# A change to a kernel

A Trainium2 kernel in Tile for eight cores. Each change is traced through the code before it is run; then its result is given, and at the end why.

## The reference

~~~python
import numpy as np
import jax
import jax.numpy as jnp
def _softmax(x, axis=-1):
    return jax.nn.softmax(x, axis=axis)
def _gelu(x):
    return jax.nn.gelu(x, approximate=True)
def _silu(x):
    return jax.nn.silu(x)
def _sigmoid(x):
    return jax.nn.sigmoid(x)
def _layernorm(x, axis=-1, eps=1e-05):
    m = jnp.mean(x, axis=axis, keepdims=True)
    v = jnp.var(x, axis=axis, keepdims=True)
    return (x - m) / jnp.sqrt(v + eps)
def _scatter_add(tgt, idx, src, axis=0):
    return tgt.at[idx].add(src)
def _segment_sum(src, seg, n):
    return jax.ops.segment_sum(src, seg, n)
kernel_name = 'mk_prb_d1_jaxref_r4_0c5936'
def setup_float32(seed: int=0):
    np.random.seed(seed)
    _w = jnp.asarray
    def _L0_attn_setup():
        import jax, jax.numpy as jnp
        import numpy as np
        HIDDEN = 512
        KEY = 512
        EPS = 1e-05
        key = jax.random.key(0)
        k1, k2, k3 = jax.random.split(key, 3)
        B, S = (4, 512)
        x = jax.random.normal(k1, (B, S, HIDDEN), dtype=jnp.float32)
        bq = 1.0 / np.sqrt(HIDDEN)
        qkv = jax.random.uniform(k2, (HIDDEN, KEY * 3), minval=-bq, maxval=bq, dtype=jnp.float32)
        bo = 1.0 / np.sqrt(KEY)
        o_proj = jax.random.uniform(k3, (KEY, HIDDEN), minval=-bo, maxval=bo, dtype=jnp.float32)
        gamma = jnp.ones((HIDDEN,), dtype=jnp.float32)
        beta = jnp.zeros((HIDDEN,), dtype=jnp.float32)
        return {'x': x, 'qkv': qkv, 'o_proj': o_proj, 'gamma': gamma, 'beta': beta}
    _L0_attn_in = _L0_attn_setup()
    def _L0_ffn_setup():
        import jax, jax.numpy as jnp
        import numpy as np
        def _sparsify_2to4(h):
            B, S, I = h.shape
            g = h.reshape(B, S, I // 4, 4)
            a = jnp.abs(g)
            _, idx = jax.lax.top_k(a, 2)
            pos = jnp.arange(4)
            mask = (pos == idx[..., 0:1]) | (pos == idx[..., 1:2])
            return (g * mask.astype(g.dtype)).reshape(B, S, I)
        key = jax.random.key(0)
        k1, k2, k3, k4 = jax.random.split(key, 4)
        B, S, H, I = (4, 512, 512, 2048)
        x = jax.random.normal(k1, (B, S, H), dtype=jnp.float32)
        w_gate = jax.random.normal(k2, (H, I), dtype=jnp.float32) / np.sqrt(H)
        w_up = jax.random.normal(k3, (H, I), dtype=jnp.float32) / np.sqrt(H)
        w_down = jax.random.normal(k4, (I, H), dtype=jnp.float32) / np.sqrt(I)
        return {'x': x, 'w_gate': w_gate, 'w_up': w_up, 'w_down': w_down}
    _L0_ffn_in = _L0_ffn_setup()
    _d = {'L0_attn_x': _L0_attn_in['x'], 'L0_attn_qkv': _L0_attn_in['qkv'], 'L0_attn_o_proj': _L0_attn_in['o_proj'], 'L0_attn_gamma': _L0_attn_in['gamma'], 'L0_attn_beta': _L0_attn_in['beta'], 'L0_ffn_w_gate': _L0_ffn_in['w_gate'], 'L0_ffn_w_up': _L0_ffn_in['w_up'], 'L0_ffn_w_down': _L0_ffn_in['w_down']}
    _x0 = _d['L0_attn_x']
    _d['L0_attn_x'] = jax.random.normal(jax.random.fold_in(jax.random.key(0), 1), (1, 2048, 512), dtype=_x0.dtype)
    del _x0
    return _d
def reference_float32(L0_attn_x, L0_attn_qkv, L0_attn_o_proj, L0_attn_gamma, L0_attn_beta, L0_ffn_w_gate, L0_ffn_w_up, L0_ffn_w_down):
    def _L0_attn_ref(x, qkv, o_proj, gamma, beta):
        import jax, jax.numpy as jnp
        import numpy as np
        HIDDEN = 512
        KEY = 512
        EPS = 1e-05
        residual = x
        mu = jnp.mean(x, axis=-1, keepdims=True)
        var = jnp.mean((x - mu) ** 2, axis=-1, keepdims=True)
        x_norm = (x - mu) / jnp.sqrt(var + EPS) * gamma + beta
        q = x_norm @ qkv[:, :KEY]
        k = x_norm @ qkv[:, KEY:2 * KEY]
        v = x_norm @ qkv[:, 2 * KEY:]
        scale = 1.0 / jnp.sqrt(jnp.float32(KEY))
        scores = jnp.einsum('bsk,btk->bst', q, k) * scale
        S_len = x.shape[1]
        causal = jnp.tril(jnp.ones((S_len, S_len), dtype=bool))
        scores = jnp.where(causal[None], scores, -jnp.inf)
        attn = jax.nn.softmax(scores, axis=-1)
        out = attn @ v
        out = out @ o_proj
        return out + residual
    def _L0_ffn_ref(x, w_gate, w_up, w_down):
        import jax, jax.numpy as jnp
        import numpy as np
        def _sparsify_2to4(h):
            B, S, I = h.shape
            g = h.reshape(B, S, I // 4, 4)
            a = jnp.abs(g)
            _, idx = jax.lax.top_k(a, 2)
            pos = jnp.arange(4)
            mask = (pos == idx[..., 0:1]) | (pos == idx[..., 1:2])
            return (g * mask.astype(g.dtype)).reshape(B, S, I)
        h = jax.nn.silu(jnp.einsum('bsh,hi->bsi', x, w_gate)) * jnp.einsum('bsh,hi->bsi', x, w_up)
        h_sparse = _sparsify_2to4(h)
        return jnp.einsum('bsi,ih->bsh', h_sparse, w_down)
    x = L0_attn_x
    xn = _layernorm(x, axis=-1)
    x = x + _L0_attn_ref(xn, L0_attn_qkv, L0_attn_o_proj, L0_attn_gamma, L0_attn_beta) + _L0_ffn_ref(xn, L0_ffn_w_gate, L0_ffn_w_up, L0_ffn_w_down)
    return x
_drawn_inputs = setup_float32
def setup_float32(seed=0):
    import zlib
    import numpy as np
    out = dict(_drawn_inputs(seed))
    spreads = {'L0_attn_gamma': (1.0, 0.6), 'L0_attn_beta': (0.0, 0.526)}
    factors = {'L0_attn_qkv': 3.124, 'L0_attn_o_proj': 2.993}
    for name, (base, spread) in spreads.items():
        noise = np.random.default_rng([zlib.crc32(name.encode()), seed]).standard_normal(out[name].shape)
        drawn = base * np.exp(spread * noise) if base else spread * noise
        out[name] = jnp.asarray(drawn.astype(out[name].dtype))
    for name, factor in factors.items():
        out[name] = (out[name] * factor).astype(out[name].dtype)
    return out
def setup_inputs():
    return {k: jnp.asarray(v).astype(jnp.bfloat16) for k, v in setup_float32(0).items()}
def reference(**inputs):
    out = reference_float32(**{k: v.astype(jnp.float32) for k, v in inputs.items()})
    return jax.tree.map(lambda v: v.astype(jnp.bfloat16), out)
~~~

## The kernel

This version passes the check below.

~~~python
from concourse import mybir
import concourse.bass as bass
from concourse.libnrt import PhysicalAddress
from concourse.replica_groups import get_dma_mask_from_physical, logical_to_physical_core_id
F32 = mybir.dt.float32
BF16 = mybir.dt.bfloat16
I32 = mybir.dt.int32
ALU = mybir.AluOpType
ACTF = mybir.ActivationFunctionType
ENG = mybir.EngineType
AX = mybir.AxisListType
C = 8
R = 256
H = 512
KC = H // 128
NB = 16
ENGINES = 8
EPS = 1e-5
NEG = -1e30
SCALE = 1.0 / (512.0 ** 0.5)
BANKS = [[0], [1], [2], [3, 5], [4, 6, 7]]
PIECES = [[(0, 256), (256, 512)], [(0, 256), (256, 384), (384, 512)]]
def input_shard_spec():
    return {}
def kernel(tc, ins, outs):
    nc = tc.nc
    x = ins["L0_attn_x"].rearrange("a (r c) h -> (a c) r h", c=C)
    qkv, wo = ins["L0_attn_qkv"], ins["L0_attn_o_proj"]
    gam, bet = ins["L0_attn_gamma"], ins["L0_attn_beta"]
    w_gate, w_up, w_down = ins["L0_ffn_w_gate"], ins["L0_ffn_w_up"], ins["L0_ffn_w_down"]
    out = outs[0].rearrange("a (t r c) h -> (a t) r c h", t=2, c=C)
    with (
        tc.sbuf_pool(name="once", bufs=1) as P,
        tc.sbuf_pool(name="work", bufs=2) as W,
        tc.psum_pool(name="ps", bufs=5) as PS,
        tc.psum_pool(name="pf", bufs=3) as PF,
    ):
        walls = [P.tile([128, C, 256], BF16, name=n) for n in ("wall_a", "wall_v")]
        zT_all = [
            P.tile([128, C, 16, KC, 8], BF16, name="zT_all0"),
            P.tile([128, C, KC, 128], BF16, name="zT_all1"),
        ]
        z_all = [P.tile([128, 8, H], BF16, name=f"z_all{t}") for t in range(2)]
        o_tiles = [[P.tile([128, C, 256], BF16, name=f"o_all{t}{n}") for n in range(2)] for t in range(2)]
        rows = P.tile([128, 2, H], BF16, name="rows")
        gb = P.tile([2 * KC, 128], BF16, name="gb")
        wg = [P.tile([128, KC, 512], BF16, name=f"wg{g}") for g in range(4)]
        wu = [P.tile([128, KC, 512], BF16, name=f"wu{g}") for g in range(4)]
        wd = [P.tile([128, 4, H], BF16, name=f"wd{g}") for g in range(4)]
        def load_w(eng, tiles, w, g, k0=0, k1=KC):
            return eng.dma_start(
                out=tiles[g][:, k0:k1, :],
                in_=w[k0 * 128:k1 * 128, g * 512:(g + 1) * 512].rearrange("(k p) i -> p k i", p=128),
            )
        load_w(nc.scalar, wg, w_gate, 0, 0, 2)
        pid = nc.sync.partition_id()
        xt = P.tile([128, 2, H], BF16, name="xt")
        for t in range(2):
            nc.sync.dma_start(
                out=xt[:, t, :],
                in_=x[bass.ds(pid, 1), t * 128:(t + 1) * 128, :].rearrange("c r h -> (c r) h"),
            )
        hb = nc.sync.snap(pid // 2)
        half = nc.sync.snap(pid % 2)
        wqv = P.tile([128, 2, 512], BF16, name="wqv")
        wk = P.tile([128, 2, 512], BF16, name="wk")
        wos = P.tile([128, KC, 256], BF16, name="wos")
        nc.sync.dma_start(out=wqv[:, 0, :], in_=qkv[bass.ds(hb * 128, 128), 0:512])
        for a in range(2):
            nc.sync.dma_start(out=wk[:, a, :], in_=qkv[bass.ds(half * 256 + a * 128, 128), 512:1024])
        def load_gu(g):
            return load_w(nc.sync, wg, w_gate, g), load_w(nc.sync, wu, w_up, g)
        def load_d(g):
            return nc.sync.dma_start(out=wd[g][:], in_=w_down[g * 512:(g + 1) * 512, :].rearrange("(p e) h -> p e h", e=4))
        def hold(inst, producer, why):
            tc.add_manual_dep(
                inst.ins, producer.ins.name,
                mybir.DependencyInfo(mybir.DependencyClass.Sync, mybir.DependencyReason.DATA), reason=why,
            )
        groups = [list(range(C))]
        with (
            tc.collective(
                replica_groups=groups,
                shared_outs=[v[:] for v in walls + zT_all + z_all] + [v[:] for w in o_tiles for v in w],
                sems=7 + len(PIECES[0]) + len(PIECES[1]),
            ) as cc,
            tc.manual_schedule(engines={ENG.PE, ENG.SP, ENG.Pool, ENG.DVE, ENG.Activation}),
        ):
            nc.sync.dma_start(out=wqv[:, 1, :], in_=qkv[bass.ds(hb * 128, 128), 1024:1536])
            for i, v in enumerate((gam, bet)):
                nc.sync.dma_start(out=gb[4 * i:4 * i + 4, :], in_=v.rearrange("(k p) -> k p", k=KC))
            load_w(nc.sync, wg, w_gate, 0, 2, 4)
            load_w(nc.sync, wu, w_up, 0)
            for i, v in enumerate((gam, bet)):
                nc.sync.dma_start(out=rows[:, i, :], in_=v.rearrange("(a h) -> a h", a=1).broadcast_to([128, H]))
            nc.sync.dma_start(
                out=wos[:],
                in_=wo[:, bass.ds(half * 256, 256)].rearrange("(k p) o -> p k o", p=128),
            )
            load_w(nc.sync, wg, w_gate, 1)
            load_w(nc.sync, wu, w_up, 1)
            V, G = nc.vector, nc.gpsimd
            sent, o_sems = cc.sems[6], iter(cc.sems[7:])
            iw = P.tile([128, 128], F32, name="iw")
            ip = P.tile([128, 1], I32, name="ip")
            nc.gpsimd.iota(iw[:], pattern=[[1, 128]], base=0, channel_multiplier=0, allow_small_or_imprecise_dtypes=True)
            nc.gpsimd.iota(ip[:], pattern=[[0, 1]], base=0, channel_multiplier=1)
            ipa = P.tile([128, 1], I32, name="ipa")
            ipb = P.tile([128, 1], I32, name="ipb")
            ipf = P.tile([128, 1], F32, name="ipf")
            key = P.tile([128, 1], F32, name="key")
            keyb = P.tile([128, 1], F32, name="keyb")
            onesq = P.tile([128, 128], BF16, name="onesq")
            V.memset(onesq[:], 1.0)
            ramp = P.tile([128, 512], BF16, name="ramp")
            V.memset(ramp[:], 0.0)
            epsb = P.tile([128, 2], F32, name="epsb")
            V.memset(epsb[:, 0:1], EPS)
            V.memset(epsb[:, 1:2], EPS * EPS)
            ident = P.tile([128, 128], BF16, name="ident")
            V.tensor_copy(out=ipf[:], in_=ip[:])
            V.tensor_scalar(out=ident[:], in0=iw[:], scalar1=ipf[:], scalar2=None, op0=ALU.is_equal)
            V.tensor_scalar(out=ipa[:], in0=ip[:], scalar1=15, scalar2=3, op0=ALU.bitwise_and, op1=ALU.logical_shift_left)
            V.tensor_scalar(out=ipb[:], in0=ip[:], scalar1=4, scalar2=None, op0=ALU.logical_shift_right)
            V.tensor_copy(out=key[:], in_=ipa[:])
            V.tensor_copy(out=keyb[:], in_=ipb[:])
            V.tensor_tensor(out=key[:], in0=key[:], in1=keyb[:], op=ALU.add)
            mask8 = P.tile([128, 16, 8], BF16, name="mask8")
            V.tensor_scalar(
                out=mask8[:].rearrange("p t c -> p (t c)"), in0=iw[:], scalar1=key[:], scalar2=NEG, op0=ALU.is_lt, op1=ALU.mult
            )
            pidg = nc.gpsimd.partition_id()
            mask = P.tile([128, 2, 32], BF16, name="mask")
            nc.gpsimd.memset(mask[:, 0, 16:32], 0.0)
            nc.gpsimd.memset(mask[:, 1, 0:16], NEG)
            for j in range(2):
                nc.gpsimd.tensor_copy(
                    out=mask[:, j, 16 * j:16 * j + 16], in_=mask8[:, :, bass.ds(pidg, 1)].rearrange("p t c -> p (t c)")
                )
            stats = P.tile([128, 3, 6], F32, name="stats")
            mv = P.tile([128, 2, 2], F32, name="mv")
            sd = P.tile([128, 2], F32, name="sd")
            rs = P.tile([128, 4, 2], F32, name="rs")
            ratio = P.tile([128, 2], BF16, name="ratio")
            nmr = P.tile([128, 2], F32, name="nmr")
            y = P.tile([128, 2, H], BF16, name="y")
            xn = P.tile([128, 2, H], BF16, name="xn")
            resid = P.tile([128, 2, H], F32, name="resid")
            mean, var = mv[:, :, 0], mv[:, :, 1]
            def rstd(t, i, j):
                V.bn_aggr(out=mv[:, t, :], in_=stats[:, i:j, :])
                nc.scalar.activation(out=sd[:, t:t + 1], in_=var[:, t:t + 1], func=ACTF.Sqrt, bias=epsb[:, 0:1])
            def normalise(t):
                V.reciprocal(out=rs[:, 0, t:t + 1], in_=sd[:, t:t + 1])
                V.tensor_scalar(
                    out=xn[:, t, :], in0=xt[:, t, :], scalar1=mean[:, t:t + 1], scalar2=rs[:, 0, t:t + 1],
                    op0=ALU.subtract, op1=ALU.mult,
                )
            V.bn_stats(out=stats[:, 0, :], in_=xt[:, 0, :])
            rstd(0, 0, 1)
            V.bn_stats(out=stats[:, 1, :], in_=xt[:, 1, 0:256])
            normalise(0)
            V.bn_stats(out=stats[:, 2, :], in_=xt[:, 1, 256:512])
            def transpose4(src, evac, pool=PF, tag="pf"):
                ps = pool.tile([128, KC, 128], BF16, name=tag, tag=tag)
                for k in range(KC):
                    nc.tensor.transpose(ps[:, k, :], src(k), ident[:])
                evac(ps)
            wT = P.tile([128, 4, KC, 128], BF16, name="wT")
            def wt(i, src, evac):
                transpose4(lambda k: src[:, k * 128:(k + 1) * 128], lambda ps: evac(out=wT[:, i, :, :], in_=ps[:]), PS, "sc")
            idle = PS.tile([128, 512], F32, name="sc", tag="sc")
            for _ in range(9):
                nc.tensor.matmul(idle[:], onesq[:], ramp[:], start=True, stop=True)
            xnT = P.tile([128, KC, R], BF16, name="xnT")
            zT = [P.tile([128, 16, KC, 8], BF16, name="zT0"), P.tile([128, KC, 128], BF16, name="zT1")]
            zT_rows = [zT[0][:].rearrange("p r k b -> p k b r"), zT[1][:]]
            xqT = P.tile([128, KC, R], BF16, name="xqT")
            def rows_T(t):
                transpose4(
                    lambda k: xn[:, t, k * 128:(k + 1) * 128],
                    lambda ps: V.tensor_copy(out=xnT[:, :, t * 128:(t + 1) * 128], in_=ps[:]),
                )
            wt(0, wqv[:, 0, :], nc.scalar.copy)
            rstd(1, 1, 3)
            wt(1, wk[:, 0, :], nc.scalar.copy)
            rows_T(0)
            wt(2, wk[:, 1, :], nc.scalar.copy)
            normalise(1)
            wt(3, wqv[:, 1, :], V.tensor_copy)
            psg = PS.tile([128, 2 * KC], BF16, name="sc", tag="sc")
            nc.tensor.transpose(psg[:], gb[:], ident[0:2 * KC, 0:2 * KC])
            nc.scalar.activation(out=rs[:, 2, :], in_=var, func=ACTF.Sqrt, bias=epsb[:, 1:2], scale=1.0 + EPS)
            warm = P.tile([128, 1], F32, name="warm")
            nc.scalar.activation(out=warm[:], in_=epsb[:, 0:1], func=ACTF.Silu)
            pa = PS.tile([128, 256], F32, name="sc", tag="sc")
            def query_slice():
                for a in range(2):
                    for k in range(KC):
                        nc.tensor.matmul(pa[:, a * 128:(a + 1) * 128], wT[:, 0, k, :], wT[:, 1 + a, k, :], start=k == 0, stop=k == KC - 1)
            hidden = {0: (P.tile([128, 4, R], BF16, name="h0"), W.tile([128, 4, R], BF16, name="a", tag="a"))}
            gates0 = [PF.tile([128, 2, R], F32, name="pf", tag="pf") for _ in range(2)]
            def gate0(k0, e2, r):
                for e in range(2):
                    for k in (k0, k0 + 1):
                        nc.tensor.matmul(
                            gates0[e2][:, e, r], wg[0][:, k, 2 * e2 + e::4], xnT[:, k, r],
                            start=(k, r.start, e) == (0, 0, 0), stop=k == KC - 1, skip_group_check=True,
                        )
            for k0, e2 in ((0, 0), (0, 1), (2, 0)):
                gate0(k0, e2, slice(0, 128))
            rows_T(1)
            gate0(2, 1, slice(0, 128))
            query_slice()
            for e2 in range(2):
                for k0 in (0, 2):
                    gate0(k0, e2, slice(128, R))
            V.reciprocal(out=rs[:, 2, :], in_=rs[:, 2, :])
            V.tensor_tensor(out=ratio[:], in0=sd[:], in1=rs[:, 2, :], op=ALU.mult)
            ratios = P.tile([128, 2, 128], BF16, name="ratios")
            V.tensor_copy(out=ratios[:], in_=ratio[:, :, None].broadcast_to([128, 2, 128]))
            gbc = P.tile([128, 2 * KC], F32, name="gbc")
            V.tensor_copy(out=gbc[:], in_=psg[:])
            gsc = P.tile([128, KC], F32, name="gsc")
            V.tensor_scalar(out=gsc[:], in0=gbc[:, 0:KC], scalar1=SCALE, scalar2=None, op0=ALU.mult)
            psr = PS.tile([128, R], F32, name="sc", tag="sc")
            for t in range(2):
                nc.tensor.matmul(psr[:, t * 128:(t + 1) * 128], ratios[:, t, :], ident[:], start=True, stop=True)
            ratioT = P.tile([128, R], BF16, name="ratioT")
            V.tensor_copy(out=ratioT[:], in_=psr[:])
            for t in range(2):
                src, by = xnT[:, :, t * 128:(t + 1) * 128], ratioT[:, None, t * 128:(t + 1) * 128].broadcast_to([128, KC, 128])
                if t == 0:
                    src, by = (v.rearrange("p k (b r) -> p k b r", r=16) for v in (src, by))
                V.tensor_tensor(out=zT_rows[t], in0=src, in1=by, op=ALU.mult)
            V.tensor_scalar(out=rs[:, 3, :], in0=rs[:, 0, :], scalar1=1.0, scalar2=None, op0=ALU.add)
            V.scalar_tensor_tensor(out=nmr[:], in0=mean, scalar=-1.0, in1=rs[:, 0, :], op0=ALU.mult, op1=ALU.mult)
            def second_norm(t):
                yf = W.tile([128, H], F32, name="yf", tag="yf")
                V.scalar_tensor_tensor(
                    out=yf[:], in0=xt[:, t, :], scalar=mean[:, t:t + 1], in1=rows[:, 0, :], op0=ALU.subtract, op1=ALU.mult
                )
                V.scalar_tensor_tensor(
                    out=y[:, t, :], in0=yf[:], scalar=rs[:, 2, t:t + 1], in1=rows[:, 1, :], op0=ALU.mult, op1=ALU.add
                )
            wmine = P.tile([128, 2, 256], BF16, name="wmine")
            def value_slice():
                ps = PS.tile([128, 256], F32, name="sc", tag="sc")
                for k in range(KC):
                    nc.tensor.matmul(ps[:], wT[:, 3, k, :], wos[:, k, :], start=k == 0, stop=k == KC - 1)
                nc.scalar.copy(out=wmine[:, 1, :], in_=ps[:])
            def exchange_weights(i):
                inc = cc.remote_dma_broadcast_einops(walls[i][:], wmine[:, i, :], remote_sem=cc.sems[i], repeat="R p f -> S p R f")
                cc.wait_inc(cc.sems[i], inc, acquire=[walls[i][:]])
            def exchange_keys(t):
                inc = cc.remote_dma_broadcast_einops(
                    zT_all[t][:].rearrange("p c r k b -> p c (r k b)" if t == 0 else "p c k r -> p c (k r)"),
                    zT[t][:].rearrange("p r k b -> p (r k b)" if t == 0 else "p k r -> p (k r)"),
                    remote_sem=cc.sems[2 + t], repeat="R p f -> S p R f",
                )
                cc.wait_inc(cc.sems[2 + t], inc, acquire=[zT_all[t][:]])
            def queries(t):
                for k in range(KC):
                    q = xqT[:, k, t * 128:(t + 1) * 128]
                    G.tensor_scalar(
                        out=q.rearrange("p (b r) -> p b r", r=16) if t == 0 else q, in0=zT_rows[t][:, k],
                        scalar1=gbc[:, k:k + 1], scalar2=gbc[:, KC + k:KC + k + 1], op0=ALU.mult, op1=ALU.add,
                    )
            hs = [P.tile([128, 4, R], BF16, name=f"hs{g}") for g in range(4)]
            marks, counts = {}, {}
            def gate(g, e2):
                if e2 == 0:
                    hidden[g] = (P.tile([128, 4, R], BF16, name=f"h{g}"), W.tile([128, 4, R], BF16, name="a", tag="a"))
                pg = PF.tile([128, 2, R], F32, name="pf", tag="pf")
                project(pg, wg[g], e2)
                return silu(pg)
            def silu(pg):
                s = W.tile([128, 2, R], F32, name="s", tag="s")
                nc.scalar.activation(out=s[:], in_=pg[:], func=ACTF.Silu)
                return s
            def project(ps, w, e2):
                for e in range(2):
                    for k in range(KC):
                        nc.tensor.matmul(ps[:, e, :], w[:, k, 2 * e2 + e::4], xnT[:, k, :], start=k == 0, stop=k == KC - 1)
            def up(g, e2, s):
                pu = PS.tile([128, 2, R], F32, name="sc", tag="sc")
                project(pu, wu[g], e2)
                marks[g, e2] = V.tensor_tensor(out=hidden[g][0][:, 2 * e2:2 * e2 + 2, :], in0=s[:], in1=pu[:], op=ALU.mult)
            def gate_up(g, e2):
                up(g, e2, gate(g, e2))
            def magnitude(g, e2):
                h, a = hidden[g]
                nc.scalar.activation(out=a[:, 2 * e2:2 * e2 + 2, :], in_=h[:, 2 * e2:2 * e2 + 2, :], func=ACTF.Abs)
            def compare(g):
                _, a = hidden[g]
                c = W.tile([128, 6, R], BF16, name="c", tag="c")
                counts[g] = (c, W.tile([128, 4, R], BF16, name="t", tag="t"), W.tile([128, 4, R], BF16, name="n", tag="n"))
                V.tensor_tensor(out=c[:, 1:4, :], in0=a[:, 0:3, :], in1=a[:, 1:4, :], op=ALU.is_ge)
                yield
                V.tensor_tensor(out=c[:, 4:6, :], in0=a[:, 0:2, :], in1=a[:, 2:4, :], op=ALU.is_ge)
                yield
                V.tensor_tensor(out=c[:, 0, :], in0=a[:, 0, :], in1=a[:, 3, :], op=ALU.is_lt)
                yield
            def select(g, adds, engs):
                h, _ = hidden[g]
                c, t, n = counts[g]
                adds[0].tensor_tensor(out=t[:, 0:2, :], in0=c[:, 1:3, :], in1=c[:, 4:6, :], op=ALU.add)
                yield
                adds[1].tensor_tensor(out=t[:, 2:4, :], in0=c[:, 4:6, :], in1=c[:, 2:4, :], op=ALU.add)
                yield
                V.tensor_tensor(out=n[:, 0:2, :], in0=t[:, 0:2, :], in1=c[:, 0:2, :], op=ALU.is_gt)
                V.tensor_tensor(out=n[:, 2, :], in0=t[:, 2, :], in1=c[:, 3, :], op=ALU.is_le)
                V.tensor_tensor(out=n[:, 3, :], in0=t[:, 3, :], in1=c[:, 0, :], op=ALU.is_le)
                for e2, eng in enumerate(engs):
                    sl = slice(2 * e2, 2 * e2 + 2)
                    eng.tensor_tensor(out=hs[g][:, sl, :], in0=n[:, sl, :], in1=h[:, sl, :], op=ALU.mult)
                yield
            zK = P.tile([128, KC, 8, C, 16], BF16, name="zK")
            def block_keys(b, k):
                src = zT_all[0][:, :, :, k, b] if b < 8 else zK[:, k, b - 8, :, :]
                return src.rearrange("p c r -> p (c r)")
            def relay(ks, copy):
                for k in ks:
                    copy(out=zK[:, k, :, :, :], in_=zT_all[1][:, :, k, :].rearrange("p c (b r) -> p b c r", r=16))
            load_gu(2)
            load_gu(3)
            silus = [silu(v) for v in gates0]
            nc.scalar.copy(out=wmine[:, 0, :], in_=pa[:])
            exchange_weights(0)
            for t in range(2):
                exchange_keys(t)
            for t in range(2):
                queries(t)
            for e2 in range(2):
                up(0, e2, silus[e2])
            value_slice()
            for e2 in range(2):
                magnitude(0, e2)
            for t in range(2):
                second_norm(t)
            silus = [gate(1, e2) for e2 in range(2)]
            up(1, 0, silus[0])
            magnitude(1, 0)
            list(compare(0))
            up(1, 1, silus[1])
            magnitude(1, 1)
            hold(load_d(0), marks[1, 1], "weights behind the exchanges")
            load_d(1)
            list(select(0, (V, V), (G, G)))
            def exchange_values(t):
                inc = cc.remote_dma_broadcast_einops(
                    z_all[t][:],
                    y[:, t, :], remote_sem=cc.sems[4 + t], repeat="R (b t) h -> S (R t) b h", sizes={"b": 8, "t": 16},
                )
                cc.wait_inc(cc.sems[4 + t], inc, acquire=[z_all[t][:]])
            exchange_values(0)
            exchange_weights(1)
            for t in range(2):
                G.tensor_scalar(
                    out=resid[:, t, :], in0=xt[:, t, :], scalar1=rs[:, 3, t:t + 1], scalar2=nmr[:, t:t + 1], op0=ALU.mult, op1=ALU.add
                )
            gate_up(2, 0)
            magnitude(2, 0)
            list(compare(1))
            gate_up(2, 1)
            hold(load_d(2), marks[2, 1], "weights between the exchanges")
            load_d(3)
            magnitude(2, 1)
            list(select(1, (V, V), (G, G)))
            exchange_values(1)
            gate_up(3, 0)
            magnitude(3, 0)
            list(compare(2))
            gate_up(3, 1)
            relay((2,), G.tensor_copy)
            list(select(2, (V, V), (G, G)))
            qT = P.tile([128, KC, R], BF16, name="qT")
            for k2 in range(KC):
                pq = PS.tile([128, R], F32, name="sc", tag="sc")
                for k in range(KC):
                    nc.tensor.matmul(
                        pq[:], walls[0][:, 2 * k + k2 // 2, (k2 % 2) * 128:(k2 % 2) * 128 + 128], xqT[:, k, :],
                        start=k == 0, stop=k == KC - 1,
                    )
                nc.scalar.activation(out=qT[:, k2, :], in_=pq[:], func=ACTF.Copy, scale=gsc[:, k2:k2 + 1])
            magnitude(3, 1)
            relay((0, 3), nc.scalar.copy)
            relay((1,), V.tensor_copy)
            parts = compare(3)
            next(parts)
            nc.scalar.activation(out=warm[:], in_=epsb[:, 0:1], func=ACTF.Exp)
            mx2 = P.tile([128, 2, R], BF16, name="mx2")
            mx = P.tile([128, R], BF16, name="mx")
            rmax = P.tile([128, 2], F32, name="rmax")
            nmax = P.tile([128, 2, 128], BF16, name="nmax")
            pT = [P.tile([128, 512], BF16, name=f"pT{i}") for i in range(5)]
            psum2 = P.tile([128, NB // 2, R], BF16, name="psum2")
            pair, pexp, bank = {}, {}, {}
            for i, pairs in enumerate(BANKS):
                o = 0
                for m in pairs:
                    bank[m] = i, o
                    o += 2 * (R - 32 * m)
            sbank = {}
            def scores(m):
                i, o = bank[m]
                w = R - 32 * m
                if o == 0:
                    sbank[i] = PS.tile([128, 512], F32, name="sc", tag="sc")
                pair[m] = sbank[i][:, o:o + 2 * w].rearrange("p (j w) -> p j w", j=2)
                pexp[m] = pT[i][:, o:o + 2 * w].rearrange("p (j w) -> p j w", j=2)
                for k in range(KC):
                    for j in range(2):
                        b = 2 * m + j
                        nc.tensor.matmul(
                            pair[m][:, j, 16 * j:], block_keys(b, k), qT[:, k, 16 * b:],
                            start=k == 0 and o == 0 and j == 0, stop=False, skip_group_check=True,
                        )
                nc.tensor.matmul(pair[m][:, :, 0:32], ident[:], mask[:], start=False, stop=False, skip_group_check=True)
            def running_max(m):
                if m == 0:
                    V.tensor_copy(out=mx2[:], in_=pair[m])
                else:
                    V.tensor_tensor(out=mx2[:, :, 32 * m:], in0=pair[m], in1=mx2[:, :, 32 * m:], op=ALU.max)
            for i, pairs in enumerate(BANKS):
                for m in pairs:
                    scores(m)
                for m in pairs:
                    running_max(m)
                if i in (1, 2):
                    next(parts)
            V.tensor_tensor(out=mx[:], in0=mx2[:, 0, :], in1=mx2[:, 1, :], op=ALU.max)
            selected = select(3, (V, V), (G, G))
            next(selected)
            acc = {}
            def columns(t, j):
                if (t, j) not in acc:
                    lo, hi = PIECES[t][j]
                    if t == 0:
                        full = PF.tile([128, H], F32, name="pf", tag="pf")
                        for i, (a, b) in enumerate(PIECES[0]):
                            acc[0, i] = [full[:, a:b], i == 0]
                    else:
                                                acc[t, j] = [PS.tile([128, hi - lo], F32, name="sc", tag="sc")[:], True]
                ps, first = acc[t, j]
                acc[t, j][1] = False
                return ps, first
            def down(g, t, j):
                lo, hi = PIECES[t][j]
                for e in range(4):
                    ps, first = columns(t, j)
                    nc.tensor.matmul(
                        ps, hs[g][:, e, t * 128:(t + 1) * 128], wd[g][:, e, lo:hi], start=first, stop=False, skip_group_check=True,
                    )
            uT = P.tile([128, KC, R], BF16, name="uT")
            def oproj(t, j):
                lo, hi = PIECES[t][j]
                for k in range(KC):
                    nc.tensor.matmul(
                        columns(t, j)[0], uT[:, k, t * 128:(t + 1) * 128], walls[1][:, 2 * k + lo // 256, lo % 256:lo % 256 + hi - lo],
                        start=False, stop=False, skip_group_check=True,
                    )
            def pcols(b, t):
                lo, hi = max(16 * b, 128 * t), 128 * (t + 1)
                m, j = b // 2, b % 2
                return pexp[m][:, j, lo - 32 * m:hi - 32 * m], lo - 128 * t
            rinv = P.tile([128, 2, 128], F32, name="rinv")
            def row_sums(t):
                psb = sums[:, 256 + 128 * t:384 + 128 * t]
                if t == 0:
                    parts = [pcols(b, 0) for b in range(8)]
                else:
                    parts = [(psum2[:, m, max(32 * m, 128):256], max(32 * m - 128, 0)) for m in (0, 4, 6)]
                for i, (p, lo) in enumerate(parts):
                    nc.tensor.matmul(psb[:, lo:], onesq[:], p, start=False, stop=i == len(parts) - 1, skip_group_check=True)
                V.reciprocal(out=rinv[:, t, :], in_=psb)
            def attend(t, pv, ks):
                blocks = [b for b in range(NB) if 16 * b < 128 * (t + 1)]
                for k in ks:
                    for b in blocks:
                        p, lo = pcols(b, t)
                        nc.tensor.matmul(
                            pv[:, k - ks[0], lo:], z_all[b // 8][:, b % 8, k * 128:(k + 1) * 128], p,
                            start=k == ks[0] and b == 0, stop=b == blocks[-1], skip_group_check=True,
                        )
            def values(t, pv, ks):
                for i in range(0, len(ks), 2):
                    V.tensor_tensor(
                        out=uT[:, ks[i]:ks[i] + 2, t * 128:(t + 1) * 128], in0=pv[:, i:i + 2, :],
                        in1=rinv[:, t:t + 1, :].broadcast_to([128, 2, 128]), op=ALU.mult,
                    )
            down(0, 0, 0)
            down(0, 0, 1)
            down(1, 0, 0)
            pm = PF.tile([128, 2, 128], BF16, name="pf", tag="pf")
            for t in range(2):
                nc.tensor.transpose(pm[:, t, :], mx[:, t * 128:(t + 1) * 128], ident[:])
            V.tensor_reduce(out=rmax[:], in_=pm[:], axis=AX.X, op=ALU.max)
            for t in range(2):
                V.tensor_scalar(
                    out=nmax[:, t, :], in0=rmax[:, t:t + 1].broadcast_to([128, 128]), scalar1=-1.0, scalar2=None, op0=ALU.mult
                )
            for _ in selected:
                pass
            down(1, 0, 1)
            sums = PF.tile([128, H], F32, name="pf", tag="pf")
            acc[1, 0] = [sums[:, 0:256], True]
            down(0, 1, 0)
            top = PF.tile([128, 128], F32, name="pf", tag="pf")
            nc.tensor.matmul(top[:], nmax[:, 1, :], ident[:], start=True, stop=True)
            tops = P.tile([128, 128], BF16, name="tops")
            nc.scalar.copy(out=tops[:], in_=top[:])
            for m in range(4):
                n = 128 - 32 * m
                nc.tensor.matmul(
                    pair[m][:, :, 0:n], nmax[:, 0, :], ident[:, None, 32 * m:].broadcast_to([128, 2, n]),
                    start=False, stop=True, skip_group_check=True,
                )
                nc.scalar.activation(out=pexp[m][:, :, 0:n], in_=pair[m][:, :, 0:n], func=ACTF.Exp)
            down(1, 1, 0)
            def exp_tile1(ms):
                for m in ms:
                    lo = max(128 - 32 * m, 0)
                    n = R - 32 * m - lo
                    V.tensor_tensor(
                        out=pair[m][:, :, lo:], in0=pair[m][:, :, lo:], in1=tops[:, None, 128 - n:].broadcast_to([128, 2, n]), op=ALU.add
                    )
                for m in ms:
                    lo = max(128 - 32 * m, 0)
                    if m < 4 or m == 5:
                        nc.scalar.activation(out=pexp[m][:, :, lo:], in_=pair[m][:, :, lo:], func=ACTF.Exp)
                    elif m == 7:
                        nc.scalar.activation(out=pT[4][:, 0:448], in_=sbank[4][:, 0:448], func=ACTF.Exp)
            for m in range(3):
                exp_tile1((m,))
            row_sums(0)
            pv = PF.tile([128, KC, 128], F32, name="pf", tag="pf")
            attend(0, pv, (0, 1, 2, 3))
            values(0, pv, (0, 1, 2, 3))
            exp_tile1((3, 5))
            def sum_pairs(eng, ms):
                for m in ms:
                    lo = max(128 - 32 * m, 0)
                    eng.tensor_tensor(out=psum2[:, m, 32 * m + lo:], in0=pexp[m][:, 0, lo:], in1=pexp[m][:, 1, lo:], op=ALU.add)
            def sum_more(eng, m, step, lo):
                eng.tensor_tensor(out=psum2[:, m, lo:], in0=psum2[:, m, lo:], in1=psum2[:, m + step, lo:], op=ALU.add)
            sum_pairs(G, (0, 1, 2))
            sum_more(G, 0, 1, 128)
            def gather_route(arm):
                rank = arm.logical % C
                to = PhysicalAddress.from_phys(logical_to_physical_core_id(arm.logical - rank))
                engines = [i for i in range(16) if get_dma_mask_from_physical(arm.pa.phys, to.phys) >> i & 1]
                return rank, to, sum(1 << i for i in engines[:ENGINES])
            def send(t, j):
                lo, hi = PIECES[t][j]
                n = lo // 256
                omine = P.tile([128, hi - lo], BF16, name=f"omine{t}{j}")
                V.tensor_tensor(out=omine[:], in0=columns(t, j)[0], in1=resid[:, t, lo:hi], op=ALU.add)
                o, s = o_tiles[t][n], next(o_sems)
                part = o[:, :, lo - 256 * n:hi - 256 * n]
                for arm in tc.SwitchCoreId([ENG.Pool, ENG.SP], n=128):
                    me, to, mask = gather_route(arm)
                    cc.remote_dma(
                        part[:, me, :], omine[:], remote_sem=s, local_sem=sent,
                        pid=to.pnc, routing_id=to.rid, dma_engine_mask=mask,
                    )
                    cc.wait_inc(
                        sent, ENGINES, acquire_for_writing=[omine[:]], block_collective=(t, hi) == (1, H),
                    )
                    if me == 0:
                        cc.wait_inc(s, C * ENGINES, acquire=[part])
                        if hi % 256 == 0:
                            nc.sync.dma_start(out=out[t, :, :, 256 * n:hi], in_=o[:])
            for j in range(2):
                down(2, 0, j)
            for j in range(2):
                down(3, 0, j)
                oproj(0, j)
                send(0, j)
                if j == 0:
                    down(2, 1, 0)
                    exp_tile1((4, 6, 7))
                    down(0, 1, 1)
                    sum_pairs(G, (3, 5))
                    sum_more(G, 2, 1, 128)
                    sum_more(G, 0, 2, 128)
            sum_pairs(V, (4, 6, 7))
            sum_more(V, 4, 1, 160)
            sum_more(V, 6, 1, 224)
            for ks in ((0, 1), (2, 3)):
                pv = PS.tile([128, 2, 128], F32, name="sc", tag="sc")
                attend(1, pv, ks)
                if ks[0] == 0:
                    row_sums(1)
                values(1, pv, ks)
            for j in range(len(PIECES[1])):
                for g in range((3, 1, 0)[j], 4):
                    down(g, 1, j)
                oproj(1, j)
                send(1, j)
~~~

## The check

Each version is built for the chip and then run in the instruction-level simulator with its race detector on. The run must end, and the outputs must be finite and agree with the reference within bounds. A version can fail by a data race, a semaphore race, a deadlock, NaN or inf, wrong values, a read of memory that it has not written, or a refusal by the build. The simulator fills memory that was never written with NaN and refuses most reads of bytes that still belong to an earlier tile. Tile gives a tile its slot at its first write; tiles of one tag take their slots in the order in which the code first writes them, while other ready work may be reordered; a deadlock over slots is found when the kernel is built.

## Change 1, to the kernel above

~~~diff
--- before.py
+++ after.py
@@ -43,7 +43,7 @@
         z_all = [P.tile([128, 8, H], BF16, name=f"z_all{t}") for t in range(2)]
         o_tiles = [[P.tile([128, C, 256], BF16, name=f"o_all{t}{n}") for n in range(2)] for t in range(2)]
         rows = P.tile([128, 2, H], BF16, name="rows")
-        gb = P.tile([2 * KC, 128], BF16, name="gb")
+        gb = P.tile([128, 128], BF16, name="gb")
         wg = [P.tile([128, KC, 512], BF16, name=f"wg{g}") for g in range(4)]
         wu = [P.tile([128, KC, 512], BF16, name=f"wu{g}") for g in range(4)]
         wd = [P.tile([128, 4, H], BF16, name=f"wd{g}") for g in range(4)]
@@ -87,10 +87,10 @@
             tc.manual_schedule(engines={ENG.PE, ENG.SP, ENG.Pool, ENG.DVE, ENG.Activation}),
         ):
             nc.sync.dma_start(out=wqv[:, 1, :], in_=qkv[bass.ds(hb * 128, 128), 1024:1536])
+            load_w(nc.sync, wg, w_gate, 0, 2, 4)
+            load_w(nc.sync, wu, w_up, 0)
             for i, v in enumerate((gam, bet)):
                 nc.sync.dma_start(out=gb[4 * i:4 * i + 4, :], in_=v.rearrange("(k p) -> k p", k=KC))
-            load_w(nc.sync, wg, w_gate, 0, 2, 4)
-            load_w(nc.sync, wu, w_up, 0)
             for i, v in enumerate((gam, bet)):
                 nc.sync.dma_start(out=rows[:, i, :], in_=v.rearrange("(a h) -> a h", a=1).broadcast_to([128, H]))
             nc.sync.dma_start(
@@ -103,6 +103,7 @@
             sent, o_sems = cc.sems[6], iter(cc.sems[7:])
             iw = P.tile([128, 128], F32, name="iw")
             ip = P.tile([128, 1], I32, name="ip")
+            nc.gpsimd.memset(gb[:], 0.0)
             nc.gpsimd.iota(iw[:], pattern=[[1, 128]], base=0, channel_multiplier=0, allow_small_or_imprecise_dtypes=True)
             nc.gpsimd.iota(ip[:], pattern=[[0, 1]], base=0, channel_multiplier=1)
             ipa = P.tile([128, 1], I32, name="ipa")
@@ -188,8 +189,6 @@
             wt(2, wk[:, 1, :], nc.scalar.copy)
             normalise(1)
             wt(3, wqv[:, 1, :], V.tensor_copy)
-            psg = PS.tile([128, 2 * KC], BF16, name="sc", tag="sc")
-            nc.tensor.transpose(psg[:], gb[:], ident[0:2 * KC, 0:2 * KC])
             nc.scalar.activation(out=rs[:, 2, :], in_=var, func=ACTF.Sqrt, bias=epsb[:, 1:2], scale=1.0 + EPS)
             warm = P.tile([128, 1], F32, name="warm")
             nc.scalar.activation(out=warm[:], in_=epsb[:, 0:1], func=ACTF.Silu)
@@ -219,20 +218,22 @@
             V.tensor_tensor(out=ratio[:], in0=sd[:], in1=rs[:, 2, :], op=ALU.mult)
             ratios = P.tile([128, 2, 128], BF16, name="ratios")
             V.tensor_copy(out=ratios[:], in_=ratio[:, :, None].broadcast_to([128, 2, 128]))
-            gbc = P.tile([128, 2 * KC], F32, name="gbc")
-            V.tensor_copy(out=gbc[:], in_=psg[:])
-            gsc = P.tile([128, KC], F32, name="gsc")
-            V.tensor_scalar(out=gsc[:], in0=gbc[:, 0:KC], scalar1=SCALE, scalar2=None, op0=ALU.mult)
             psr = PS.tile([128, R], F32, name="sc", tag="sc")
             for t in range(2):
                 nc.tensor.matmul(psr[:, t * 128:(t + 1) * 128], ratios[:, t, :], ident[:], start=True, stop=True)
             ratioT = P.tile([128, R], BF16, name="ratioT")
             V.tensor_copy(out=ratioT[:], in_=psr[:])
+            psg = PS.tile([128, 2 * KC], F32, name="sc", tag="sc")
+            nc.tensor.matmul(psg[:], gb[:], ident[:, 0:2 * KC], start=True, stop=True)
+            gbc = P.tile([128, 2 * KC], F32, name="gbc")
+            gsc = P.tile([128, KC], F32, name="gsc")
             for t in range(2):
                 src, by = xnT[:, :, t * 128:(t + 1) * 128], ratioT[:, None, t * 128:(t + 1) * 128].broadcast_to([128, KC, 128])
                 if t == 0:
                     src, by = (v.rearrange("p k (b r) -> p k b r", r=16) for v in (src, by))
                 V.tensor_tensor(out=zT_rows[t], in0=src, in1=by, op=ALU.mult)
+            V.tensor_copy(out=gbc[:], in_=psg[:])
+            V.tensor_scalar(out=gsc[:], in0=gbc[:, 0:KC], scalar1=SCALE, scalar2=None, op0=ALU.mult)
             V.tensor_scalar(out=rs[:, 3, :], in0=rs[:, 0, :], scalar1=1.0, scalar2=None, op0=ALU.add)
             V.scalar_tensor_tensor(out=nmr[:], in0=mean, scalar=-1.0, in1=rs[:, 0, :], op0=ALU.mult, op1=ALU.mult)
             def second_norm(t):
~~~

### Trace

1. The diff, hunk by hunk.
 - `gb` grows from `[2 * KC, 128]` = [8,128] to [128,128] BF16 in pool `once`; 256 bytes per partition either way.
 - The two `gb` DMAs on the sync queue move behind the remaining `wg[0]` load and the `wu[0]` load.
 - `nc.gpsimd.memset(gb[:], 0.0)` is added ahead of the two iotas.
 - The PE transpose into BF16 `psg` (tag `sc`) is removed from its place after `wt(3, ...)`.
 - `psg` becomes an F32 [128,8] `sc` tile after `psr`, written by a matmul of `gb` against `ident[:, 0:8]`; the copies to `gbc` and `gsc` move behind the two `zT` multiplies.

2. Space for `gb`. A tile of fewer partitions still reserves its bytes on all 128, and the free size stays 128 × 2 = 256 bytes. No growth.

3. DMA move. Are the new neighbours independent? `load_w(nc.sync, wg, w_gate, 0, 2, 4)` and `load_w(nc.sync, wu, w_up, 0)` touch `wg0` and `wu0` only. The DMAs still fill `gb[0:4]` with gamma and `gb[4:8]` with beta, as [k, p]. Only timing moves.

4. Is the matmul form legal and equal to the old transpose? Matmul computes lhsT.T @ rhs: `gb` is [K=128, M=128], `ident[:, 0:8]` is [K=128, N=8], the output is [128, 8] F32 in one bank, `start=True`. Entry (p, n) is sum over q of gb[q, p]·ident[q, n] = gb[n, p]. Columns 0–3 are gamma and 4–7 beta, provided rows 0–7 hold them and rows 8–127 are finite. Rows 8–127 have no writer other than the memset, so a memset is needed for them.

5. When does the memset act relative to the DMAs? In code order the writers of `gb` are:
 - `nc.sync.dma_start(out=gb[4 * i:4 * i + 4, :], ...)` for i=0 (rows 0–3), then i=1 (rows 4–7);
 - then the `rows`, `wos`, `wg1` and `wu1` loads, the `iw` and `ip` declarations, and `nc.gpsimd.memset(gb[:], 0.0)` over rows 0–127.

 The memset covers rows 0–7 too and stands later. Dependencies are tracked from the traced order of accesses, so this is a write-after-write edge: the memset waits for both DMAs and then writes. That rules out a race, but fixes the order as fill, then clear. No later line writes `gb`.

6. Following the zeros. `nc.tensor.matmul(psg[:], gb[:], ident[:, 0:2 * KC], ...)` reads an all-zero `gb`, so `psg` = 0, `gbc` = 0 and `gsc` = 0·SCALE = 0. In `queries`, `scalar1=gbc[:, k:k + 1]` and the beta scalar are 0, so `xqT` = 0 for every k and t. Then `pq` = 0, and `activation(... scale=gsc[:, k2:k2 + 1])` gives `qT` = 0.

7. Do the zeros become NaN? Each score is 0 or the mask's −1e30. Every causal row has its own key visible, so the maximum is 0, `nmax` is 0, visible exponentials are 1 and masked ones 0. Sums run from 1 to 2048, and `V.reciprocal` stays finite. Attention becomes a uniform average over the visible keys.

8. Does uniform attention stay within bounds? The reference uses gamma with log spread 0.6, beta spread 0.526 and qkv multiplied by 3.124, which gives varied scores and weights away from uniform. `y` takes gamma and beta from `rows`, not `gb`, so the values themselves are right but wrongly weighted; `o_proj` is scaled by 2.993, so the term is material in the output. Late rows average some two thousand keys and lose most of it. The numeric bound is not printed, yet the loss is structural.

9. Slots of `sc` with five buffers. First writes: `idle`, wt 0–3 fill five; `pa`, `psr`, `psg` take slots freed by `idle` and the early wt evacuations; `up(0,0)` and `up(0,1)` follow, then `value_slice`. `pa` is read by the `wmine` copy, which stands before `value_slice` in code. `psg` is released by the `gbc` copy on DVE, which waits for data only on the matmul and stands behind the two `zT` multiplies in DVE's order. No cycle.

10. Does the memset block Pool for ever? It waits on two sync DMAs that need nothing from Pool. The iotas behind it, and through them `ident`, start late, without a cycle. Pool writes only SBUF here; DVE reads PSUM.

11. `gbc` is written on DVE before the Pool `queries` read it, and `gsc` before the `qT` activations. Both orders hold by code order of the tracked accesses.

12. Weighing. The one fault is the memset after the fills; it is certain on every schedule because the write-after-write edge enforces it. Everything stays finite and ordered, so the forecast is a completed run with wrong outputs.

Verdict before the run: it gives wrong values (chance of passing: 4 in 100).

### Result

The version gave wrong values.

~~~text
AssertionError: relative error 7.733041e-01 > 2e-2
assert 0.7733040558204266 < 0.02
~~~

## Trying a fix

Steps 5 and 6 found it: `nc.gpsimd.memset(gb[:], 0.0)` follows both fills. The relative error 7.733041e-01 against 2e-2 fits the zeroed `xqT` and uniform attention. The clear must precede the `gb` DMAs yet stay for rows 8–127; the other printed memsets already precede their fills.

~~~diff
--- before.py
+++ after.py
@@ -88,4 +88,5 @@
         ):
             nc.sync.dma_start(out=wqv[:, 1, :], in_=qkv[bass.ds(hb * 128, 128), 1024:1536])
+            nc.gpsimd.memset(gb[:], 0.0)
             load_w(nc.sync, wg, w_gate, 0, 2, 4)
             load_w(nc.sync, wu, w_up, 0)
@@ -104,5 +105,4 @@
             iw = P.tile([128, 128], F32, name="iw")
             ip = P.tile([128, 1], I32, name="ip")
-            nc.gpsimd.memset(gb[:], 0.0)
             nc.gpsimd.iota(iw[:], pattern=[[1, 128]], base=0, channel_multiplier=0, allow_small_or_imprecise_dtypes=True)
             nc.gpsimd.iota(ip[:], pattern=[[0, 1]], base=0, channel_multiplier=1)
~~~

The fills now come after the clear in traced order, so each DMA waits for the memset, rows 0–7 keep gamma and beta, and rows 8–127 stay zero for the matmul. The new wait of the sync queue on Pool makes no cycle, since the memset waits on nothing inside the kernel. Space and the `sc` order are unchanged. The remaining risk is a second fault hidden by the zeros, and none is visible in the moved `psg`, `gbc` and `gsc` lines. Chance of passing: 93 in 100.

The patched version passed the check.

The run confirms that the clear ahead of both fills meets the bound; the patched version was not run on a chip. The patch cures the fault and keeps every part of the change except the memset's old place. It adds a wait: the `gb` DMAs, and the sync loads queued behind them, now wait for a Pool memset. Directly before the `gb` DMA loop would serve too.

## Why change 1 failed

Tile takes its write-after-write order from the traced order of accesses, a language rule: of a whole-tile clear and a partial fill, the one that stands later in the code decides the bytes that they share. Before the change no clear of `gb` existed, and the transpose read only its 8 filled rows, so no order was at stake. A chip would give wrong values too, since the ordered program itself erases the gamma and beta in `gb`, and no checker rule is involved. This was not run on a chip.

The trace in hindsight. The forecast before the first run was right. Step 5 decided it, by listing the writers of `gb` in code order and seeing that no later line refills it; step 6 carried the zeros to `qT`.

Step 9's order "`up(0,0)` and `up(0,1)` follow, then `value_slice`" holds, since the `pu` tiles of those two calls are the only `sc` tiles first written between `psg` and the tile of `value_slice`. Step 7's "Sums run from 1 to 2048" recounts correctly over 8 × 256 rows: the first row sees one key, the last 2048.

The first result settles step 8, which left the size of the error open because the bound was not printed. The patched version keeps the same matmul and tile order, so its pass supports steps 4, 9 and 11 in the simulator.

To carry over. When a change adds a clear of a whole tile that other writes fill in part, check that the clear stands in code order before every fill that it overlaps and whose bytes are read later, since Tile's write-after-write tracking keeps the written order and will preserve the mistake.
